# Expert-score selection in the last FFN phase: one PSUM tensor for all banks, the clamped last score replicated beside the dense scores, and the output accumulator moved within its bank

A Trainium2 kernel in raw Bass, reviewed for correctness before it was run.

## The reference

~~~python
import numpy as np
import jax
import jax.numpy as jnp
def _softmax(x, axis=-1):
    return jax.nn.softmax(x, axis=axis)
def _gelu(x):
    return jax.nn.gelu(x, approximate=True)
def _silu(x):
    return jax.nn.silu(x)
def _sigmoid(x):
    return jax.nn.sigmoid(x)
def _layernorm(x, axis=-1, eps=1e-05):
    m = jnp.mean(x, axis=axis, keepdims=True)
    v = jnp.var(x, axis=axis, keepdims=True)
    return (x - m) / jnp.sqrt(v + eps)
def _scatter_add(tgt, idx, src, axis=0):
    return tgt.at[idx].add(src)
def _segment_sum(src, seg, n):
    return jax.ops.segment_sum(src, seg, n)
kernel_name = 'mk_xattn_ffn_d2_seqx_r8_f35d84'
def setup_inputs(seed: int=0):
    np.random.seed(seed)
    _w = jnp.asarray
    def _rec_inputs():
        import jax
        import jax.numpy as jnp
        _rk = jax.random.key(seed)
        x = -0.0005207 + 1.001 * jax.random.normal(jax.random.fold_in(_rk, 1), (32, 128, 128), jnp.float32)
        _lenS = 128 - jax.random.randint(jax.random.fold_in(_rk, 7), (32,), 0, max(1, 128 // 4) + 1, jnp.int32)
        _lenS2 = 77 - jax.random.randint(jax.random.fold_in(_rk, 8), (32,), 0, max(1, 77 // 4) + 1, jnp.int32)
        _ctx_1024P = jax.random.normal(jax.random.fold_in(_rk, 11), (32, 16, 128), jnp.float32)
        _ctx_1024c = jax.random.dirichlet(jax.random.fold_in(_rk, 511), 0.3 * jnp.ones((16,), jnp.float32), (32, 77))
        _ctx_1024t = jnp.einsum('bsk,bkd->bsd', _ctx_1024c, _ctx_1024P)
        _ctx_1024t = _ctx_1024t * jax.lax.rsqrt(jnp.mean(jnp.square(_ctx_1024t)) + 1e-12) * 0.953939
        ctx_1024 = 2.81802e-05 + 1.00001 * (_ctx_1024t + 0.3 * jax.random.normal(jax.random.fold_in(_rk, 611), (32, 77, 128), jnp.float32))
        return (x, ctx_1024)
    x, ctx_1024 = _rec_inputs()
    def _L0_xattn_setup():
        import jax, jax.numpy as jnp
        import numpy as np
        E = 128
        H = 16
        D = E // H
        key = jax.random.key(seed)
        ks = jax.random.split(key, 12)
        B, Tq, Tk = (2, 128, 1024)
        s = 0.02
        return {'hidden_states': jax.random.normal(ks[0], (B, Tq, E), jnp.float32), 'key_value_states': jax.random.normal(ks[1], (B, Tk, E), jnp.float32), 'Wq': jax.random.normal(ks[2], (E, E), jnp.float32) * s, 'bq': jnp.zeros((E,), jnp.float32), 'Wk': jax.random.normal(ks[3], (E, E), jnp.float32) * s, 'bk': jnp.zeros((E,), jnp.float32), 'Wv': jax.random.normal(ks[4], (E, E), jnp.float32) * s, 'bv': jnp.zeros((E,), jnp.float32), 'Wo': jax.random.normal(ks[5], (E, E), jnp.float32) * s, 'bo': jnp.zeros((E,), jnp.float32), 'stride': 16}
    _L0_xattn_all = _L0_xattn_setup()
    _L0_xattn_in = {k: v for k, v in _L0_xattn_all.items() if k in ('Wq', 'bq', 'Wk', 'bk', 'Wv', 'bv', 'Wo', 'bo')}
    del _L0_xattn_all
    def _L0_ffn_setup():
        import jax, jax.numpy as jnp
        import numpy as np
        key = jax.random.key(seed)
        k1, k2, k3, k4 = jax.random.split(key, 4)
        B, T, M = (4, 256, 128)
        E, F = (16, 512)
        x = jax.random.normal(k1, (B, T, M), dtype=jnp.float32) * 0.02
        Wg = jax.random.normal(k2, (M, E), dtype=jnp.float32) * 0.02
        w1 = jax.random.normal(k3, (E, M, F), dtype=jnp.float32) * 0.02
        w2 = jax.random.normal(k4, (E, F, M), dtype=jnp.float32) * 0.02
        return {'x': x, 'Wg': Wg, 'w1': w1, 'w2': w2}
    _L0_ffn_all = _L0_ffn_setup()
    _L0_ffn_in = {k: v for k, v in _L0_ffn_all.items() if k in ('Wg', 'w1', 'w2')}
    del _L0_ffn_all
    def _L1_xattn_setup():
        import jax, jax.numpy as jnp
        import numpy as np
        B, T, D = (8, 256, 128)
        key = jax.random.key(seed)
        kq, kk, kv = jax.random.split(key, 3)
        return {'query': jax.random.normal(kq, (B, T, D), dtype=jnp.float32), 'key': jax.random.normal(kk, (B, T, D), dtype=jnp.float32), 'value': jax.random.normal(kv, (B, T, D), dtype=jnp.float32)}
    _L1_xattn_all = _L1_xattn_setup()
    _L1_xattn_in = {k: v for k, v in _L1_xattn_all.items() if k in ()}
    del _L1_xattn_all
    def _L1_ffn_setup():
        import jax, jax.numpy as jnp
        import numpy as np
        B, T, H = (2, 256, 128)
        I = 512
        HEADS = 4
        RET = 128
        NUM_EXPERTS = 512
        NUM_KEYS = 64
        K = 8
        key = jax.random.key(seed)
        ks = jax.random.split(key, 7)
        return {'hidden_states': jax.random.normal(ks[0], (B, T, H), jnp.float32), 'W_up': jax.random.normal(ks[1], (I, H), jnp.float32) * 0.02, 'W_down': jax.random.normal(ks[2], (H, I), jnp.float32) * 0.02, 'W_q': jax.random.normal(ks[3], (HEADS * RET, H), jnp.float32) * 0.02, 'keys': jax.random.normal(ks[4], (HEADS, NUM_KEYS, 2, RET // 2), jnp.float32) * 0.02, 'down_embed': jax.random.normal(ks[5], (NUM_EXPERTS, H), jnp.float32) * 0.02, 'up_embed': jax.random.normal(ks[6], (NUM_EXPERTS, H), jnp.float32) * 0.02}
    _L1_ffn_all = _L1_ffn_setup()
    _L1_ffn_in = {k: v for k, v in _L1_ffn_all.items() if k in ('W_up', 'W_down', 'W_q', 'keys', 'down_embed', 'up_embed')}
    del _L1_ffn_all
    return {'x': x, 'ctx_1024': ctx_1024, 'L0_xattn_Wq': _L0_xattn_in['Wq'], 'L0_xattn_bq': _L0_xattn_in['bq'], 'L0_xattn_Wk': _L0_xattn_in['Wk'], 'L0_xattn_bk': _L0_xattn_in['bk'], 'L0_xattn_Wv': _L0_xattn_in['Wv'], 'L0_xattn_bv': _L0_xattn_in['bv'], 'L0_xattn_Wo': _L0_xattn_in['Wo'], 'L0_xattn_bo': _L0_xattn_in['bo'], 'L0_ffn_Wg': _L0_ffn_in['Wg'], 'L0_ffn_w1': _L0_ffn_in['w1'], 'L0_ffn_w2': _L0_ffn_in['w2'], 'L1_ffn_W_up': _L1_ffn_in['W_up'], 'L1_ffn_W_down': _L1_ffn_in['W_down'], 'L1_ffn_W_q': _L1_ffn_in['W_q'], 'L1_ffn_keys': _L1_ffn_in['keys'], 'L1_ffn_down_embed': _L1_ffn_in['down_embed'], 'L1_ffn_up_embed': _L1_ffn_in['up_embed']}
def reference(x, ctx_1024, L0_xattn_Wq, L0_xattn_bq, L0_xattn_Wk, L0_xattn_bk, L0_xattn_Wv, L0_xattn_bv, L0_xattn_Wo, L0_xattn_bo, L0_ffn_Wg, L0_ffn_w1, L0_ffn_w2, L1_ffn_W_up, L1_ffn_W_down, L1_ffn_W_q, L1_ffn_keys, L1_ffn_down_embed, L1_ffn_up_embed):
    import jax
    import jax.numpy as jnp
    def _L0_xattn_ref(hidden_states, key_value_states, Wq, bq, Wk, bk, Wv, bv, Wo, bo, stride):
        import jax, jax.numpy as jnp
        import numpy as np
        E = 128
        H = 16
        D = E // H
        B, Tq, _ = hidden_states.shape
        Tk = key_value_states.shape[1]
        scaling = D ** (-0.5)
        Q = (hidden_states @ Wq.T + bq).reshape(B, Tq, H, D).transpose(0, 2, 1, 3)
        K = (key_value_states @ Wk.T + bk).reshape(B, Tk, H, D).transpose(0, 2, 1, 3)
        V = (key_value_states @ Wv.T + bv).reshape(B, Tk, H, D).transpose(0, 2, 1, 3)
        m = Tk // stride
        idx = jnp.arange(H)[:, None] + stride * jnp.arange(m)[None, :]
        gather = idx[None, :, :, None]
        Kg = jnp.take_along_axis(K, gather, axis=2)
        Vg = jnp.take_along_axis(V, gather, axis=2)
        scores = jnp.einsum('bhqd,bhkd->bhqk', Q, Kg) * scaling
        attn = jax.nn.softmax(scores, axis=-1)
        out = jnp.einsum('bhqk,bhkd->bhqd', attn, Vg)
        out = out.transpose(0, 2, 1, 3).reshape(B, Tq, E)
        return out @ Wo.T + bo
    def _L0_ffn_ref(x, Wg, w1, w2):
        import jax, jax.numpy as jnp
        import numpy as np
        d = x.shape[-1]
        xr = x.reshape(-1, d)
        S = xr.shape[0]
        E = Wg.shape[1]
        C = (S + E - 1) // E
        gate = jax.nn.softmax(xr @ Wg, axis=-1)
        idx = jnp.argmax(gate, axis=1)
        gates_s = jnp.take_along_axis(gate, idx[:, None], axis=1)[:, 0]
        onehot = jax.nn.one_hot(idx, E, dtype=jnp.int32)
        loc = jnp.sum((jnp.cumsum(onehot, axis=0) - 1) * onehot, axis=1)
        valid = loc < C
        loc_pad = jnp.minimum(loc, C)
        dispatched = jnp.zeros((E, C + 1, d), dtype=x.dtype).at[idx, loc_pad].set(xr)
        dispatched = dispatched[:, :C]
        h = jax.nn.relu(jnp.einsum('ecm,emf->ecf', dispatched, w1))
        expert_out = jnp.einsum('ecf,efm->ecm', h, w2)
        gathered = expert_out[idx, jnp.minimum(loc, C - 1)]
        combined = gathered * (gates_s * valid.astype(x.dtype))[:, None]
        return combined.reshape(x.shape)
    def _L1_xattn_ref(query, key, value):
        import jax, jax.numpy as jnp
        import numpy as np
        B, T, D = (8, 256, 128)
        d = query.shape[-1]
        scores = jnp.einsum('bqd,bkd->bqk', query, key) * d ** (-0.5)
        tril = jnp.tril(jnp.ones((query.shape[1], key.shape[1]), dtype=bool))
        scores = jnp.where(tril, scores, -jnp.inf)
        attn = jax.nn.softmax(scores, axis=-1)
        return jnp.einsum('bqk,bkd->bqd', attn, value)
    def _L1_ffn_ref(hidden_states, W_up, W_down, W_q, keys, down_embed, up_embed):
        import jax, jax.numpy as jnp
        import numpy as np
        B, T, H = (2, 256, 128)
        I = 512
        HEADS = 4
        RET = 128
        NUM_EXPERTS = 512
        NUM_KEYS = 64
        K = 8
        b, t, hd = hidden_states.shape
        h, nk, _, n = keys.shape
        q = jnp.einsum('btd,ed->bte', hidden_states, W_q)
        q = q.reshape(b, t, 2, h, n).transpose(2, 0, 1, 3, 4)
        sim = jnp.einsum('pbthn,hkpn->pbthk', q, keys)
        scores_xy, idx_xy = jax.lax.top_k(sim, K)
        sx, sy = (scores_xy[0], scores_xy[1])
        ix, iy = (idx_xy[0], idx_xy[1])
        all_scores = (sx[..., :, None] + sy[..., None, :]).reshape(b, t, h, K * K)
        all_idx = (ix[..., :, None] * nk + iy[..., None, :]).reshape(b, t, h, K * K)
        scores, pk = jax.lax.top_k(all_scores, K)
        indices = jnp.take_along_axis(all_idx, pk, axis=-1)
        de = down_embed[indices]
        ue = up_embed[indices]
        w = jax.nn.silu(jnp.einsum('btd,bthkd->bthk', hidden_states, de) * jax.nn.softmax(scores, axis=-1))
        experts_states = jnp.einsum('bthk,bthkd->btd', w, ue)
        dense = jnp.einsum('bti,di->btd', jax.nn.silu(jnp.einsum('btd,id->bti', hidden_states, W_up)), W_down)
        return dense + experts_states
    x = x + _L0_xattn_ref(_layernorm(x, axis=-1), ctx_1024, L0_xattn_Wq, L0_xattn_bq, L0_xattn_Wk, L0_xattn_bk, L0_xattn_Wv, L0_xattn_bv, L0_xattn_Wo, L0_xattn_bo, 16)
    x = x + _L0_ffn_ref(_layernorm(x, axis=-1), L0_ffn_Wg, L0_ffn_w1, L0_ffn_w2)
    x = x + _L1_xattn_ref(_layernorm(x, axis=-1), ctx_1024, ctx_1024)
    x = x + _L1_ffn_ref(_layernorm(x, axis=-1), L1_ffn_W_up, L1_ffn_W_down, L1_ffn_W_q, L1_ffn_keys, L1_ffn_down_embed, L1_ffn_up_embed)
    return x
_drawn_inputs = setup_inputs
def setup_inputs(seed=0):
    import zlib
    import numpy as np
    out = dict(_drawn_inputs(seed))
    spreads = {'L0_xattn_bq': (0.0, 0.8),
     'L0_xattn_bk': (0.0, 0.8),
     'L0_xattn_bv': (0.0, 0.401),
     'L0_xattn_bo': (0.0, 0.1)}
    factors = {'L0_xattn_Wq': 8.0,
     'L0_xattn_Wk': 8.0,
     'L0_ffn_Wg': 8.0,
     'L0_ffn_w1': 8.0,
     'L0_ffn_w2': 8.0,
     'L1_ffn_W_q': 8.0,
     'L1_ffn_keys': 8.0,
     'L1_ffn_down_embed': 8.0,
     'L1_ffn_up_embed': 7.226}
    for name, (base, spread) in spreads.items():
        noise = np.random.default_rng([zlib.crc32(name.encode()), seed]).standard_normal(out[name].shape)
        drawn = base * np.exp(spread * noise) if base else spread * noise
        out[name] = jnp.asarray(drawn.astype(out[name].dtype))
    for name, factor in factors.items():
        out[name] = (out[name] * factor).astype(out[name].dtype)
    return out
~~~

## The kernel before

This version passed the check below.

Parts that the change does not touch are left out, as marked.

~~~python
from contextlib import ExitStack
import numpy as np
import concourse.bass as bass
from concourse import mybir
F32 = mybir.dt.float32
BF16 = mybir.dt.bfloat16
U32 = mybir.dt.uint32
ALU = mybir.AluOpType
ACT = mybir.ActivationFunctionType
AXX = mybir.AxisListType.X
P = 128
D = 128
NT = 32
BT = 4
TT = 2 * BT
NB = NT // BT
NI = NB // 2
TK = 77
HEADS_A = 16
DH = D // HEADS_A
KJ = TK // HEADS_A
KA = KJ * HEADS_A
NE = 16
CAP = NT * P // NE
F = 512
FC = F // P
NBUF = 4
HP = 4
NK = 64
TOP = 8
PE_N = 512
XI = PE_N // NK
LATE = 4
SUMS = TOP + (TOP - 1) * LATE
DENSE = XI * NK
WIDE = DENSE + SUMS
ROOM = WIDE + SUMS
HD = 1
LAST_HEADS = (1, 2, 3, 0)
EPS = 1e-5
MASKED = -1e30
DUMP = NT * P
class Steps:
    def __init__(self, eng, sem):
        self.eng, self.sem, self.n = eng, sem, 0
    def turn(self):
        self.eng.sem_clear(self.sem)
        self.n = 0
    def mark(self, ins):
        ins.then_inc(self.sem, 1)
        self.n += 1
        return self.n
    def need(self, n):
        self.eng.wait_ge(self.sem, n)
    def __call__(self, ins):
        self.need(self.mark(ins))
def program(nc, a):
    with ExitStack() as ctx:
        def sb(name, shape, dt=F32):
            return ctx.enter_context(nc.sbuf_tensor(f"{name}_sb", shape, dt))
        def sem(name):
            return ctx.enter_context(nc.semaphore(name))
        bank = [ctx.enter_context(nc.psum_tensor(f"bank{n}", [P, 512], F32)) for n in range(8)]
        two = range(2)
        x_all = sb("x_all", [P, NT, D])
        ctx_nat = sb("ctx_nat", [TK, NT, D])
        ctx_t = sb("ctx_t", [P, NT, TK])
        ident = sb("ident", [P, P])
        head_mask = sb("head_mask", [P, KA])
        before = sb("before", [P, P], BF16)
        ones_bf = sb("ones_bf", [P, P], BF16)
        causal = sb("causal", [P, TK])
        expert_less = sb("expert_less", [P, NE])
        centre = sb("centre", [P, P])
        dump_row = sb("dump_row", [P, NT])
        minus_half = sb("minus_half", [P, TT])
        eps1 = sb("eps1", [P, 1])
        eps_d = sb("eps_d", [P, 1])
        arena = sb("arena", [P, 4, HP * ROOM])
        vv = [arena[:, p, :].rearrange("p (h w) -> p h w", h=HP) for p in two]
        pp = [arena[:, 2 + p, 0:HP * WIDE].rearrange("p (h w) -> p h w", h=HP) for p in two]
        zeros = arena[:, 2, 0:1024]
        he = [arena[:, 0, p * FC * CAP:(p + 1) * FC * CAP].rearrange("p (c s) -> p c s", c=FC) for p in two]
        xe = [arena[:, 1, b * CAP:(b + 1) * CAP].rearrange("p (s d) -> p s d", s=2) for b in range(NBUF)]
        xe_t = [arena[:, 1, (NBUF + p) * CAP:(NBUF + p + 1) * CAP] for p in two]
        ye = [arena[:, 1, (NBUF + 2 + p) * CAP:(NBUF + 3 + p) * CAP].rearrange("p (s d) -> p s d", s=2) for p in two]
        xh_t = [arena[:, 3, p * BT * P:(p + 1) * BT * P].rearrange("p (b t) -> p b t", b=BT) for p in two]
        wq = sb("wq", [P, D])
        wk_t = sb("wk_t", [P, D])
        wv_t = sb("wv_t", [P, D])
# ... lines 91 to 98 left out
        w_up_t = sb("w_up_t", [P, F])
        w_down_t = sb("w_down_t", [P, FC, D])
        down_t = sb("down_t", [P, PE_N])
        up_e = sb("up_e", [P, FC, D])
        wq1 = sb("wq1", [P, HP, D])
        keys1 = sb("keys1", [P, HP, NK])
# ... lines 105 to 135 left out
        w1 = [sb(f"w1_{b}", [P, F]) for b in range(NBUF)]
        w2 = [sb(f"w2_{b}", [P, FC, D]) for b in range(NBUF)]
        made_row = sb("made_row", [P, NT], U32)
        yg = [sb(f"yg{p}", [P, BT, D]) for p in two]
# ... lines 140 to 147 left out
        x3_t = sb("x3_t", [P, NT, P])
        first = [sb(f"first{p}", [P, HP, 3 * TOP]) for p in two]
        sim_y = [sb(f"sim_y{p}", [P, HP - 1, NK]) for p in two]
        picked_all = sb("picked", [P, 2, HP * WIDE])
        picked = [picked_all[:, p, :].rearrange("p (h w) -> p h w", h=HP) for p in two]
        made_x = picked_all[:, :, :].rearrange("p o w -> p (o w)")[:, 0:NT * D].rearrange("p (n d) -> p n d", n=NT)
        xt = [sb(f"xt{p}", [P, P]) for p in two]
        h1 = [sb(f"h1{p}", [P, FC, P]) for p in two]
        near = [sb(f"near{p}", [P, HP, 3 * TOP]) for p in two]
        best = [sb(f"best{p}", [P, HP, TOP]) for p in two]
        bexp = [sb(f"bexp{p}", [P, HP, TOP]) for p in two]
        bsum = [sb(f"bsum{p}", [P, HP]) for p in two]
        w_t = [sb(f"w_t{p}", [P, FC, P]) for p in two]
        wts_kv, wts_a, wts_d, wts_z, ctx_in = map(sem, "wts_kv wts_a wts_d wts_z ctx_in".split())
        held, cleared = sem("held"), sem("cleared")
# ... lines 163 to 167 left out
         sc_mm, shift_ready, exp_ready, attn_ready, at_mm, at_ready, o_mm, x1_ready, xh_ready, xht_mm, xht_ready,
         lg_mm, lshift_ready, lexp_ready, oh_ready, carry_ready, loc_mm, loc_read, loc_ready, rows_ready, wg_mm, wg_ready) = map(sem, (
            "stat1_ready rstd1_ready stat2_ready rstd2_ready xn_ready xnt_mm xnt_ready kv_mm km_ready vm_ready g_mm g_ready u_mm u_ready "
            "sc_mm shift_ready exp_ready attn_ready at_mm at_ready o_mm x1_ready xh_ready xht_mm xht_ready "
            "lg_mm lshift_ready lexp_ready oh_ready carry_ready loc_mm loc_read loc_ready rows_ready wg_mm wg_ready").split())
        scattered = [[sem(f"scattered{n}{p}") for p in two] for n in two]
        w_in = [sem(f"w_in{b}") for b in range(NBUF)]
        xe_in = [sem(f"xe_in{b}") for b in range(NBUF)]
        xet_mm, xet_ready, h_mm, h_lo, h_hi, y_mm, y_ready = map(sem, "xet_mm xet_ready h_mm h_lo h_hi y_mm y_ready".split())
        y_out = [sem(f"y_out{p}") for p in two]
        made_row_ready = sem("made_row_ready")
        gathered = [sem(f"gathered{n}") for n in range(NB)]
        cc_mm, cc_ready = sem("cc_mm"), sem("cc_ready")
        (x2_ready, cstat2_ready, crstd2_ready, cstat3_ready, crstd3_ready, cxnt_mm, cxnt_ready, csc_mm, cmax_ready, cbias_ready, cexp_ready, cpt_mm,
         cpt_ready, co_mm, x3_ready, croot3_ready) = map(sem, (
            "x2_ready cstat2_ready crstd2_ready cstat3_ready crstd3_ready cxnt_mm cxnt_ready csc_mm cmax_ready cbias_ready cexp_ready cpt_mm "
            "cpt_ready co_mm x3_ready croot3_ready").split())
        (down_mm, xt3_mm, xt3_ready, cxh_ready, sim_mm, sim_ready, score_mm, up_mm, h1_ready, near_ready, vv_ready,
         best_ready, own_ready, bexp_ready, norm_ready, pp_ready, picked_ready, weighed, silu_ready, tail_ready, wt_mm,
         out_mm, x4_ready) = map(sem, (
            "down_mm xt3_mm xt3_ready cxh_ready sim_mm sim_ready score_mm up_mm h1_ready near_ready vv_ready "
            "best_ready own_ready bexp_ready norm_ready pp_ready picked_ready weighed silu_ready tail_ready wt_mm "
            "out_mm x4_ready").split())
        xt_in = [sem(f"xt_in{p}") for p in two]
        wt_ready = [sem(f"wt_ready{p}") for p in two]
        def sims(p):
            return bank[4 * p + 1][:, :].rearrange("p (s h k) -> p s h k", s=2, h=HP)
        def top_y(p):
            return sims(p)[:, 0][:, :, 0:TOP]
        def most(p):
            return sims(p)[:, 0][:, :, TOP]
        stored = [sem(f"stored{p}") for p in two]
        ctx_row = ctx_t[:, :, :].rearrange("p n k -> p (n k)")
        pieces = [(lo, min(lo + 512, NT * TK)) for lo in range(0, NT * TK, 512)]
        block = ctx.enter_context(nc.Block())
        FIRST = 0
        def load_expert(eng, e, b):
            eng.dma_start(w1[b][:, :], a["w1"][bass.ds(e, 1), :, :].rearrange("o m f -> m (o f)")).then_inc(w_in[b], 16)
            eng.dma_start(w2[b][:, :, :], a["w2"][bass.ds(e, 1), :, :].rearrange("o (c f) m -> f (o c) m", c=FC)
                          ).then_inc(w_in[b], 16)
        x_rows = a["x"].rearrange("b t d -> t b d")
        out_rows = a["out"].rearrange("b t d -> t b d")
        def begin(eng, sems, by=1):
            for s in sems:
                eng.sem_inc(s, by)
        def hold(eng, s, value):
            eng.wait_ge(s, value)
            eng.sem_inc(held, 1)
        @block.sync
        def _(sp):
            begin(sp, (*x_in, *xe_in, *y_out, *xt_in), 16)
            def load_blocks(i):
                for p in two:
                    sp.wait_ge(x_in[p], 16 + 32 * i)
                    sp.dma_start(x_all[:, bass.ds(i * TT + p * BT, BT), :],
# ... lines 223 to 229 left out
            for b in range(NBUF):
                load_expert(sp, b, b)
            sp.dma_start(ctx_nat[:, :, :], a["ctx"].rearrange("b k d -> k b d")).then_inc(ctx_in, 16)
            for t, src in ((w_up_t[:, :], a["w_up_t"]), (w_down_t[:, :, :], a["w_down_t"].rearrange("(c i) d -> i c d", c=FC)),
                           (down_t[:, :], a["down_t"]), (up_e[:, :, :], a["up_e"].rearrange("(c i) d -> i c d", c=FC))):
                sp.dma_start(t, src).then_inc(wts_d, 16)
            with sp.Fori(2, NI) as i:
# ... lines 237 to 240 left out
            def load_slots(i, b):
                sp.wait_ge(xe_in[b], 16 + 16 * i)
                sp.dma_start(xe[b][:, :, :],
                             a["slots"][bass.ds(i * NBUF * CAP + b * CAP, CAP), :].rearrange("(s p) d -> p s d", p=P)
                             ).then_inc(xe_in[b], 16)
            def experts(i, more):
                for b in range(NBUF):
                    if more:
                        sp.wait_ge(xet_mm, 1 + NBUF * i + b + 1)
                        load_slots(i + 1, b)
                    sp.wait_ge(y_ready, 1 + NBUF * i + b + 1)
                    sp.dma_start(a["made"][bass.ds(i * NBUF * CAP + b * CAP, CAP), :].rearrange("(s p) d -> p s d", p=P),
                                 ye[b % 2][:, :, :]).then_inc(y_out[b % 2], 16)
                    if more:
                        load_expert(sp, i * NBUF + NBUF + b, b)
            for b in range(NBUF):
# ... lines 257 to 266 left out
            def store_d(i):
                for p in two:
                    sp.wait_ge(x4_ready, 1 + 2 * i + p + 1)
                    sp.dma_start(out_rows[:, bass.ds(i * 2 + p, 1), :],
                                 x_all[:, bass.ds(i * 2 + p, 1), :]).then_inc(stored[p], 16)
# ... lines 272 to 283 left out
        def _(pool):
# ... lines 285 to 310 left out
            def roots1(i):
# ... lines 312 to 316 left out
                step(pool.tensor_tensor(nb[:, :], mv[:, :, 0], rstd[:, :], ALU.mult))
                pool.tensor_scalar(nb[:, :], nb[:, :], -1.0, None, ALU.mult).then_inc(rstd1_ready, 1)
            def roots2(i):
                pool.wait_ge(stat2_ready, 2 * i + 2)
# ... lines 321 to 324 left out
                step(pool.tensor_tensor(nb2[:, :], mv2[:, :, 0], rstd2[:, :], ALU.mult))
                pool.tensor_scalar(nb2[:, :], nb2[:, :], -1.0, None, ALU.mult).then_inc(rstd2_ready, 1)
            def counts(i):
                pool.wait_ge(oh_ready, i + 1)
# ... lines 329 to 331 left out
                pool.wait_ge(loc_mm, i + 1)
                pool.tensor_tensor(carry[:, :], carry[:, :], oh_sums[:, 0, :], ALU.add).then_inc(carry_ready, 1)
            def rows(i):
                tiles = slice(i * TT, i * TT + TT)
# ... lines 336 to 376 left out
            def biases3(g):
# ... lines 378 to 381 left out
                step(pool.tensor_tensor(cnb[p][:, :], cmv3[p][:, :, 0], crstd[p][:, :], ALU.mult))
                pool.tensor_scalar(cnb[p][:, :], cnb[p][:, :], -1.0, None, ALU.mult).then_inc(crstd3_ready, 1)
            for p in two:
                pool.wait_ge(y_out[p], 16 + 16 * (NE // 2))
# ... lines 386 to 394 left out
            def sums(i, p):
                pool.wait_ge(near_ready, 2 * i + p + 1)
                pool.tensor_tensor(vv[p][:, 0:HP - 1, 0:DENSE].rearrange("p h (i j) -> p h i j", i=XI),
                                   near[p][:, 0:HP - 1, TOP:2 * TOP].unsqueeze(3).broadcast_to([P, HP - 1, XI, NK]),
                                   sim_y[p][:, :, :].unsqueeze(2).broadcast_to([P, HP - 1, XI, NK]),
                                   ALU.add).then_inc(vv_ready, 1)
            def weigh(i, p):
                pool.wait_ge(pp_ready, 2 * i + p + 1)
                pool.wait_ge(picked_ready, 1 + 2 * i + p + 1)
                pool.tensor_tensor(pp[p][:, :, :], pp[p][:, :, :], picked[p][:, :, :], ALU.mult).then_inc(weighed, 1)
            with pool.Fori(0, NT // 2 - 1) as i:
                sums(i, 0)
# ... lines 407 to 412 left out
            pool.wait_ge(pp_ready, NT)
            pool.wait_ge(picked_ready, 1 + NT)
            for h in LAST_HEADS:
                pool.tensor_tensor(pp[1][:, h, :], pp[1][:, h, :], picked[1][:, h, :], ALU.mult).then_inc(weighed, 1)
        @block.scalar
        def _(act):
# ... lines 419 to 427 left out
            def copy(done, dst, src):
                act.activation(dst, src, ACT.Copy).then_inc(done, 1)
            def normalise(first, dst, scale, bias, done):
                for t in range(BT):
                    ins = act.activation(dst[:, t, :], x_all[:, first + t, :], ACT.Identity,
# ... lines 433 to 467 left out
            def choice_exps(i):
                act.wait_ge(lshift_ready, i + 1)
                act.activation(lexp[:, :, :], lexp[:, :, :], ACT.Exp).then_inc(lexp_ready, 1)
            def turn(i, j, more):
                exps(i, 0)
                if j is not None:
# ... lines 474 to 596 left out
            def best_exps(i):
                for p in two:
                    act.wait_ge(best_ready, 1 + 2 * i + p + 1)
                    act.activation(bexp[p][:, :, :], best[p][:, :, :], ACT.Exp).then_inc(bexp_ready, 1)
            def exps(i, p):
                act.wait_ge(best_ready, 1 + 2 * i + p + 1)
# ... lines 603 to 605 left out
                act.wait_ge(own_ready, 2 * i + p + 1)
                act.activation(pp[p][:, :, :], vv[p][:, :, 0:WIDE], ACT.Exp).then_inc(pp_ready, 1)
            def silus(i, p):
                act.wait_ge(norm_ready, 2 * i + p + 1)
# ... lines 610 to 613 left out
            def weights_out(i, p):
                act.wait_ge(wt_mm, 2 * i + p + 1)
                copy(wt_ready[p], w_t[p][:, :, :], bank[4 * p][:, :].rearrange("p (c t) -> p c t", c=FC))
            def turn(i, j, more):
                if j is not None:
                    silus(j, 1)
# ... lines 620 to 651 left out
        def _(pe):
# ... lines 653 to 674 left out
            def tokens_t(i, p):
# ... lines 676 to 680 left out
                ins.then_inc(xnt_mm, 1)
            def scores(i, p):
                pe.wait_ge(xnt_ready, 2 * i + p + 1)
                pe.wait_ge(g_ready, 2 * i + p + 1)
# ... lines 685 to 720 left out
            def places(i):
# ... lines 722 to 730 left out
                pe.matmul(o.rearrange("p (b e) -> p b e", b=TT), ones_bf[:, :],
                          carry[:, :].unsqueeze(1).broadcast_to([P, TT, NE]), start=False, stop=True).then_inc(loc_mm, 1)
            pe.wait_ge(wts_kv, 64)
            keys_values(0, 0)
# ... lines 735 to 741 left out
            tokens_t(0, 1)
            def turn(i, j, more):
                scores(i, 0)
                if j is not None:
# ... lines 746 to 823 left out
            def tokens_t(g):
# ... lines 825 to 829 left out
                ins.then_inc(cxnt_mm, 1)
            def scores(g):
                p = g % 2
                pe.wait_ge(cxnt_ready, g + 1)
# ... lines 834 to 863 left out
            tokens_t(0)
            scores(0)
            tokens_t(1)
            probabilities_t(0)
            scores(1)
            for g in range(NB - 1):
                attention(g)
                if g:
                    last_tokens_t(g - 1)
                if g + 2 < NB:
                    tokens_t(g + 2)
                probabilities_t(g + 1)
                if g + 2 < NB:
                    scores(g + 2)
            attention(NB - 1)
            last_tokens_t(NB - 2)
            pe.wait_ge(wts_d, 64)
            def keys(i):
                for p in two:
                    pe.wait_ge(xt_in[p], 32 + 16 * i)
                    pe.wait_ge(best_ready, 1 + 2 * i - 2 + p + 1 if i is not FIRST else 1)
                    pe.matmul(bank[4 * p + 1][:, :], xt[p][:, :], z1[:, :], start=True, stop=True).then_inc(sim_mm, 1)
            def up(i, p):
                pe.wait_ge(h1_ready, 1 + 2 * i - 2 + p + 1 if i is not FIRST else 1)
                for c in range(FC):
                    ins = pe.matmul(bank[4 * p][:, c * P:(c + 1) * P], w_up_t[:, c * P:(c + 1) * P], xt[p][:, :],
                                    start=True, stop=True)
                ins.then_inc(up_mm, 1)
            def scores(i, p):
                pe.wait_ge(picked_ready, 1 + 2 * i - 2 + p + 1 if i is not FIRST else 1)
                pe.matmul(bank[4 * p + 2][:, :], xt[p][:, :], down_t[:, :], start=True, stop=True).then_inc(score_mm, 1)
            def down(i, p):
                pe.wait_ge(h1_ready, 1 + 2 * i + p + 1)
                pe.wait_ge(x4_ready, 1 + 2 * i - 2 + p + 1 if i is not FIRST else 1)
                for c in range(FC):
                    pe.matmul(bank[4 * p + 3][:, 0:D], h1[p][:, c, :], w_down_t[:, c, :], start=c == 0, stop=False)
            def back(j, p, more=True):
                pe.wait_ge(tail_ready, 2 * j + p + 1)
                if more:
                    pe.wait_ge(h1_ready, 1 + 2 * j + 2 + p + 1)
                for c in range(FC):
                    for h in range(HP):
                        n = P - 1 if c == FC - 1 and h > 0 else P
                        ins = pe.matmul(bank[4 * p][0:n, c * P:(c + 1) * P], pp[p][:, h, c * P:c * P + n], ident[:, :],
                                        is_transpose=True, start=h == 0, stop=h == HP - 1)
                ins.then_inc(wt_mm, 1)
            def add_experts(j, p):
                pe.wait_ge(wt_ready[p], 1 + j + 1)
                for c in range(FC):
                    ins = pe.matmul(bank[4 * p + 3][:, 0:D], w_t[p][:, c, :], up_e[:, c, :], start=False, stop=c == FC - 1)
                ins.then_inc(out_mm, 1)
            def turn(i, j, more):
                if j is not None:
                    back(j, 0)
                    back(j, 1)
                if more:
                    keys(i + 1)
                if j is not None:
                    add_experts(j, 0)
                    add_experts(j, 1)
                for p in two:
                    down(i, p)
                    if more:
                        scores(i + 1, p)
                        up(i + 1, p)
            pe.wait_ge(cmax_ready, NB)
            keys(FIRST)
            for p in two:
                scores(FIRST, p)
            for p in two:
                up(FIRST, p)
            last_tokens_t(NB - 1)
            pe.wait_ge(xt3_ready, NB)
            turn(FIRST, None, True)
            with pe.Fori(1, NT // 2 - 1) as i:
                turn(i, i - 1, True)
            turn(NT // 2 - 1, NT // 2 - 2, False)
            back(NT // 2 - 1, 0, more=False)
            pe.wait_ge(cleared, 1)
            for n, h in enumerate(LAST_HEADS):
                pe.wait_ge(silu_ready, NT + n)
                for c in range(FC):
                    if h == 0 and c == FC - 1:
                        pe.wait_ge(tail_ready, NT)
                    rows = P - 1 if c == FC - 1 and h > 0 else P
                    ins = pe.matmul(bank[4][0:rows, c * P:(c + 1) * P], pp[1][:, h, c * P:c * P + rows], ident[:, :],
                                    is_transpose=True, start=False, stop=n == HP - 1, skip_group_check=True)
            ins.then_inc(wt_mm, 1)
            for p in two:
                add_experts(NT // 2 - 1, p)
        @block.vector
        def _(dve):
            begin(dve, (y_ready, x4_ready, best_ready, picked_ready))
            step = Steps(dve, dve_steps)
            def own_tile(i, p, t):
                return x_all[:, i * TT + p * BT + t, :]
            def own_statistics(i, p, bn, mv, done):
                for t in range(BT):
                    ins = dve.bn_stats(bn[:, p * BT + t, :], own_tile(i, p, t))
                step(ins)
                for t in range(BT):
                    ins = dve.bn_aggr(mv[:, p * BT + t, :], bn[:, p * BT + t, :])
                ins.then_inc(done, 1)
            def statistics1(i, p):
                if i:
                    dve.wait_ge(rstd1_ready, i)
                hold(dve, x_in[p], 16 + 32 * i + 32)
                own_statistics(i, p, bn, mv, stat1_ready)
            def keys_values(i, p):
                dve.wait_ge(kv_mm, 2 * i + p + 1)
                if i:
                    dve.wait_ge(sc_mm, 2 * (i - 1) + p + 1)
                    dve.wait_ge(u_mm, 2 * (i - 1) + p + 1)
                kv = bank[p][:, :].rearrange("p (v b k) -> p v b k", v=2, b=BT)
                for v, (dst, bias, done) in enumerate(((km, bk, km_ready), (vm, bv, vm_ready))):
                    dve.scalar_tensor_tensor(out=dst[p][:, :, :], in0=kv[:, v], scalar=bias[:, 0:1],
                                             in1=head_mask[:, :].unsqueeze(1).broadcast_to([P, BT, KA]),
                                             op0=ALU.add, op1=ALU.mult).then_inc(done, 1)
            def values(i, p):
                dve.wait_ge(u_mm, 2 * i + p + 1)
                if i:
                    dve.wait_ge(o_mm, 2 * (i - 1) + p + 1)
                dve.scalar_tensor_tensor(out=uv[p][:, :, :], in0=bo_rows[:, :].unsqueeze(1).broadcast_to([KA, BT, D]),
                                         scalar=1.0 / HEADS_A,
                                         in1=bank[p][0:KA, :].rearrange("p (b d) -> p b d", b=BT),
                                         op0=ALU.mult, op1=ALU.add).then_inc(u_ready, 1)
            def shift(i, p):
                dve.wait_ge(sc_mm, 2 * i + p + 1)
# ... lines 992 to 996 left out
                dve.tensor_tensor(attn[p][:, :, :].rearrange("p b (j h) -> p b j h", j=KJ), s,
                                  m.unsqueeze(2).broadcast_to([P, BT, KJ, HEADS_A]), ALU.subtract).then_inc(shift_ready, 1)
            def divide(i, p):
                dve.wait_ge(exp_ready, 2 * i + p + 1)
                s = attn[p][:, :, :].rearrange("p b (j h) -> p b j h", j=KJ)
                m = ssum[p][:, :].rearrange("p (b h) -> p b h", b=BT)
                step(dve.tensor_reduce(m, s.rearrange("p b j h -> p b h j"), AXX, ALU.add))
                step(dve.reciprocal(ssum[p][:, :], ssum[p][:, :]))
                dve.tensor_tensor(s, s, m.unsqueeze(2).broadcast_to([P, BT, KJ, HEADS_A]), ALU.mult).then_inc(attn_ready, 1)
            def add_attention(i, p):
                blk = x_all[:, i * TT + p * BT:i * TT + p * BT + BT, :]
                dve.wait_ge(o_mm, 2 * i + p + 1)
                dve.tensor_tensor(blk, blk, bank[4 + p][:, :].rearrange("p (b d) -> p b d", b=BT), ALU.add).then_inc(x1_ready, 1)
            def statistics2(i, p):
                if i:
# ... lines 1012 to 1014 left out
            def choices(i):
                lg = bank[7][:, 0:TT * NE].rearrange("p (b e) -> p b e", b=TT)
                numbers = expert_less[:, :].unsqueeze(1).broadcast_to([P, TT, NE])
                dve.wait_ge(lg_mm, 2 * i + 2)
                if i:
# ... lines 1020 to 1028 left out
            def choice_shift(i):
# ... lines 1030 to 1032 left out
                dve.tensor_tensor(lexp[:, :, :], logit[:, :, :], rstd2[:, :].unsqueeze(2).broadcast_to([P, TT, NE]),
                                  ALU.mult).then_inc(lshift_ready, 1)
            def locations(i):
                dve.wait_ge(loc_mm, i + 1)
# ... lines 1037 to 1039 left out
                dve.tensor_tensor(place[:, :, :], onehot[:, :, :],
                                  bank[7][:, 256:256 + TT * NE].rearrange("p (b e) -> p b e", b=TT),
                                  ALU.mult).then_inc(loc_read, 1)
                dve.wait_ge(loc_read, i + 1)
                dve.tensor_reduce(loc[:, :], place[:, :, :], AXX, ALU.add).then_inc(loc_ready, 1)
            def gates(i):
                dve.wait_ge(lexp_ready, i + 1)
# ... lines 1047 to 1049 left out
                step(dve.tensor_tensor(gate[:, i * TT:i * TT + TT], lsum[:, :], valid[:, :], ALU.mult))
            def turn(i, j, more):
                shift(i, 0)
                if j is not None:
# ... lines 1054 to 1080 left out
            dve.wait_ge(wts_a, 16 * 5)
            dve.tensor_copy(bq_rows[:, :], bq[:, :].broadcast_to([P, P])).then_inc(wg_ready, 1)
            keys_values(0, 0)
            keys_values(0, 1)
# ... lines 1085 to 1150 left out
            def biases(g):
                p = g % 2
                dve.wait_ge(crstd2_ready, g + 1)
                dve.wait_ge(cmax_ready, g + 1)
                dve.tensor_tensor(cbias[p][:, :], cmax[p][:, :], cscale[p][:, :], ALU.mult).then_inc(cbias_ready, 1)
            def shares(g):
                p = g % 2
                dve.wait_ge(cexp_ready, g + 1)
                step(dve.reciprocal(csum[p][:, :], csum[p][:, :]))
            def add_attention(g):
                p = g % 2
                dve.wait_ge(co_mm, g + 1)
                for t in range(BT):
                    n = g * BT + t
                    ins = dve.scalar_tensor_tensor(out=tile(n), in0=bank[4 * p + 3][:, t * D:(t + 1) * D],
                                                   scalar=csum[p][:, t:t + 1], in1=tile(n), op0=ALU.mult, op1=ALU.add)
                ins.then_inc(x3_ready, 1)
            step.turn()
# ... lines 1169 to 1190 left out
            def near_tops(i, p):
                hold(dve, sim_ready, 2 * i + p + 1)
                for h in range(HP):
                    ins = dve.max(first[p][:, h, 0:TOP], sims(p)[:, 0, h, 0:NK - XI])
                step(ins)
                for h in range(HP):
                    ins = dve.max(top_y(p)[:, h, :], sims(p)[:, 1, h, :])
                for h in range(HP):
                    ins = dve.max(first[p][:, h, 2 * TOP:3 * TOP], first[p][:, h, 0:2 * TOP])
                step(ins)
                step(dve.tensor_tensor(most(p), first[p][:, :, 2 * TOP], top_y(p)[:, :, 0], ALU.add))
                dve.tensor_tensor(near[p][:, :, :], first[p][:, :, :], most(p).unsqueeze(2).broadcast_to([P, HP, 3 * TOP]),
                                  ALU.subtract).then_inc(near_ready, 1)
            def own_sums(i, p):
                dve.wait_ge(near_ready, 2 * i + p + 1)
                dve.tensor_tensor(vv[p][:, HP - 1, 0:DENSE].rearrange("p (i j) -> p i j", i=XI),
                                  near[p][:, HP - 1, TOP:2 * TOP].unsqueeze(2).broadcast_to([P, XI, NK]),
                                  sims(p)[:, 1, HP - 1, :].unsqueeze(1).broadcast_to([P, XI, NK]),
                                  ALU.add).then_inc(own_ready, 1)
            def best_pairs(i, p):
                dve.wait_ge(near_ready, 2 * i + p + 1)
                top = top_y(p)
                dst = vv[p][:, :, DENSE:ROOM].rearrange("p h (s w) -> p h s w", s=2)
                firsts = near[p][:, :, :].rearrange("p h (s k) -> p h s k", s=3)[:, :, 0:3:2]
                dve.tensor_tensor(dst[:, :, :, 0:TOP], firsts[:, :, :, 0:1].broadcast_to([P, HP, 2, TOP]),
                                  top.unsqueeze(2).broadcast_to([P, HP, 2, TOP]), ALU.add)
                for s in two:
                    ins = dve.tensor_tensor(dst[:, :, s, TOP:SUMS].rearrange("p h (r c) -> p h r c", c=LATE),
                                            firsts[:, :, s, 1:TOP].unsqueeze(3).broadcast_to([P, HP, TOP - 1, LATE]),
                                            top[:, :, 0:LATE].unsqueeze(2).broadcast_to([P, HP, TOP - 1, LATE]), ALU.add)
                step(ins)
                for h in range(HP):
                    ins = dve.max(best[p][:, h, :], vv[p][:, h, WIDE:ROOM])
                ins.then_inc(best_ready, 1)
            def pick(i, p):
                got = bank[4 * p + 2]
                dve.wait_ge(best_ready, 1 + 2 * i + p + 1)
                dve.wait_ge(vv_ready, 2 * i + p + 1)
                dve.wait_ge(own_ready, 2 * i + p + 1)
                dve.wait_ge(score_mm, 2 * i + p + 1)
                for lo, hi, scores in ((DENSE, WIDE, got[:, PE_N - 1:PE_N].broadcast_to([P, SUMS])), (0, DENSE, got[:, :])):
                    for h in range(HP):
                        ins = dve.scalar_tensor_tensor(out=picked[p][:, h, lo:hi], in0=vv[p][:, h, lo:hi],
                                                       scalar=best[p][:, h, TOP - 1:TOP], in1=scores,
                                                       op0=ALU.is_ge, op1=ALU.mult)
                ins.then_inc(picked_ready, 1)
            def norms(i, p):
                dve.wait_ge(bexp_ready, 2 * i + p + 1)
                step(dve.tensor_reduce(bsum[p][:, :], bexp[p][:, :, :], AXX, ALU.add))
                dve.reciprocal(bsum[p][:, :], bsum[p][:, :]).then_inc(norm_ready, 1)
            def tail(j, p, last=None):
                dve.wait_ge(silu_ready, 2 * j + p + 1 if last is None else NT + HP - 1)
                dve.tensor_reduce(pp[p][:, 0, PE_N - 1:PE_N], pp[p][:, :, PE_N - 1:WIDE], mybir.AxisListType.XY, ALU.add
                                  ).then_inc(tail_ready, 1)
            def result(j, p):
                dve.wait_ge(out_mm, 2 * j + p + 1)
                xs = x_all[:, bass.ds(2 * j + p, 1), :].rearrange("p o d -> p (o d)")
                dve.tensor_tensor(xs, xs, bank[4 * p + 3][:, 0:D], ALU.add).then_inc(x4_ready, 1)
            def turn(i, j, more):
                step.turn()
                best_pairs(i, 1)
                if j is not None:
                    tail(j, 1)
                pick(i, 0)
                norms(i, 0)
                pick(i, 1)
                if j is not None:
                    result(j, 0)
                norms(i, 1)
                if j is not None:
                    result(j, 1)
                if more:
                    near_tops(i + 1, 0)
                    own_sums(i + 1, 0)
                    best_pairs(i + 1, 0)
                tail(i, 0)
                if more:
                    near_tops(i + 1, 1)
                    own_sums(i + 1, 1)
            step.turn()
            near_tops(0, 0)
            own_sums(0, 0)
            best_pairs(0, 0)
            near_tops(0, 1)
            own_sums(0, 1)
            turn(0, None, True)
            with dve.Fori(1, NT // 2 - 1) as i:
                turn(i, i - 1, True)
            turn(NT // 2 - 1, NT // 2 - 2, False)
            dve.wait_ge(h1_ready, 1 + NT)
            dve.memset(bank[4][:, :], 0.0).then_inc(cleared, 1)
# ... lines 1282 to 1284 left out
def kernel(**inputs):
# ... lines 1286 to 1290 left out
    arrays = {
        "x": i["x"], "ctx": i["ctx_1024"], "ctx_t": i["ctx_1024"].transpose(2, 0, 1),
        "wq": i["L0_xattn_Wq"], "wk_t": i["L0_xattn_Wk"].T, "wv_t": i["L0_xattn_Wv"].T, "wo_t": i["L0_xattn_Wo"].T,
        "bq": i["L0_xattn_bq"], "bk": i["L0_xattn_bk"], "bv": i["L0_xattn_bv"], "bo": i["L0_xattn_bo"],
        "wg": i["L0_ffn_Wg"], "w1": i["L0_ffn_w1"], "w2": i["L0_ffn_w2"],
        "w_up_t": i["L1_ffn_W_up"].T, "w_down_t": i["L1_ffn_W_down"].T, "w_q": i["L1_ffn_W_q"], "keys": keys,
        "down_t": i["L1_ffn_down_embed"].T, "up_e": i["L1_ffn_up_embed"],
    }
    arrays = {name: np.ascontiguousarray(value) for name, value in arrays.items()}
    nc = bacc.Bacc("TRN2", target_bir_lowering=False, num_devices=1)
    args = {name: nc.dram_tensor(name, value.shape, F32, kind="ExternalInput").ap() for name, value in arrays.items()}
    args["out"] = nc.dram_tensor("out", (NT, P, D), F32, kind="ExternalOutput").ap()
    args["slots"] = nc.dram_tensor("slots", (DUMP + NT * P, D), F32, kind="Internal").ap()
    args["made"] = nc.dram_tensor("made", (NE * CAP, D), F32, kind="Internal").ap()
    program(nc, args)
    return run_bass_kernel_spmd(nc, [arrays], core_ids=[0]).results[0]["out"]
~~~

## The change

The change makes `pick` use one vector instruction per head instead of two. A second small matmul replicates the score of the last expert into the first 36 columns of the bank after the dense scores. A single 548-column read then covers both parts. The FFN accumulator moves to columns 128 to 255 of that same bank, and the tensor engine gains waits on `picked_ready` so that it does not write the bank while it is being read.

~~~diff
--- before.py
+++ after.py
@@ -59,9 +59,10 @@
         def sb(name, shape, dt=F32):
             return ctx.enter_context(nc.sbuf_tensor(f"{name}_sb", shape, dt))
         def sem(name):
             return ctx.enter_context(nc.semaphore(name))
-        bank = [ctx.enter_context(nc.psum_tensor(f"bank{n}", [P, 512], F32)) for n in range(8)]
+        banks = ctx.enter_context(nc.psum_tensor("banks", [P, 8 * 512], F32))
+        bank = [banks[:, n * 512:(n + 1) * 512] for n in range(8)]
         two = range(2)
         x_all = sb("x_all", [P, NT, D])
         ctx_nat = sb("ctx_nat", [TK, NT, D])
         ctx_t = sb("ctx_t", [P, NT, TK])
@@ -191,8 +192,12 @@
         xt_in = [sem(f"xt_in{p}") for p in two]
         wt_ready = [sem(f"wt_ready{p}") for p in two]
         def sims(p):
             return bank[4 * p + 1][:, :].rearrange("p (s h k) -> p s h k", s=2, h=HP)
+        def scores_of(p):
+            return banks[:, (4 * p + 2) * 512:(4 * p + 2) * 512 + WIDE]
+        def results(p):
+            return bank[4 * p + 3][:, P:P + D]
         def top_y(p):
             return sims(p)[:, 0][:, :, 0:TOP]
         def most(p):
             return sims(p)[:, 0][:, :, TOP]
@@ -890,14 +895,20 @@
                                     start=True, stop=True)
                 ins.then_inc(up_mm, 1)
             def scores(i, p):
                 pe.wait_ge(picked_ready, 1 + 2 * i - 2 + p + 1 if i is not FIRST else 1)
-                pe.matmul(bank[4 * p + 2][:, :], xt[p][:, :], down_t[:, :], start=True, stop=True).then_inc(score_mm, 1)
+                pe.matmul(bank[4 * p + 2][:, :], xt[p][:, :], down_t[:, :], start=True, stop=True)
+            def last_scores(p, first=False):
+                pe.matmul(bank[4 * p + 3][:, 0:SUMS], xt[p][:, :], down_t[:, PE_N - 1:PE_N].broadcast_to([P, SUMS]),
+                          start=first, stop=True, skip_group_check=True).then_inc(score_mm, 1)
             def down(i, p):
                 pe.wait_ge(h1_ready, 1 + 2 * i + p + 1)
-                pe.wait_ge(x4_ready, 1 + 2 * i - 2 + p + 1 if i is not FIRST else 1)
+                if i is not FIRST:
+                    pe.wait_ge(x4_ready, 1 + 2 * i - 2 + p + 1)
+                else:
+                    pe.wait_ge(picked_ready, 1 + p + 1)
                 for c in range(FC):
-                    pe.matmul(bank[4 * p + 3][:, 0:D], h1[p][:, c, :], w_down_t[:, c, :], start=c == 0, stop=False)
+                    pe.matmul(results(p), h1[p][:, c, :], w_down_t[:, c, :], start=c == 0, stop=False)
             def back(j, p, more=True):
                 pe.wait_ge(tail_ready, 2 * j + p + 1)
                 if more:
                     pe.wait_ge(h1_ready, 1 + 2 * j + 2 + p + 1)
@@ -906,12 +917,14 @@
                         n = P - 1 if c == FC - 1 and h > 0 else P
                         ins = pe.matmul(bank[4 * p][0:n, c * P:(c + 1) * P], pp[p][:, h, c * P:c * P + n], ident[:, :],
                                         is_transpose=True, start=h == 0, stop=h == HP - 1)
                 ins.then_inc(wt_mm, 1)
-            def add_experts(j, p):
+            def add_experts(j, p, more=True):
                 pe.wait_ge(wt_ready[p], 1 + j + 1)
+                if more:
+                    pe.wait_ge(picked_ready, 1 + 2 * j + 2 + p + 1)
                 for c in range(FC):
-                    ins = pe.matmul(bank[4 * p + 3][:, 0:D], w_t[p][:, c, :], up_e[:, c, :], start=False, stop=c == FC - 1)
+                    ins = pe.matmul(results(p), w_t[p][:, c, :], up_e[:, c, :], start=False, stop=c == FC - 1)
                 ins.then_inc(out_mm, 1)
             def turn(i, j, more):
                 if j is not None:
                     back(j, 0)
@@ -924,17 +937,19 @@
                 for p in two:
                     down(i, p)
                     if more:
                         scores(i + 1, p)
+                        last_scores(p)
                         up(i + 1, p)
             pe.wait_ge(cmax_ready, NB)
             keys(FIRST)
             for p in two:
                 scores(FIRST, p)
-            for p in two:
-                up(FIRST, p)
             last_tokens_t(NB - 1)
             pe.wait_ge(xt3_ready, NB)
+            for p in two:
+                last_scores(p, first=True)
+                up(FIRST, p)
             turn(FIRST, None, True)
             with pe.Fori(1, NT // 2 - 1) as i:
                 turn(i, i - 1, True)
             turn(NT // 2 - 1, NT // 2 - 2, False)
@@ -949,9 +964,9 @@
                     ins = pe.matmul(bank[4][0:rows, c * P:(c + 1) * P], pp[1][:, h, c * P:c * P + rows], ident[:, :],
                                     is_transpose=True, start=False, stop=n == HP - 1, skip_group_check=True)
             ins.then_inc(wt_mm, 1)
             for p in two:
-                add_experts(NT // 2 - 1, p)
+                add_experts(NT // 2 - 1, p, more=False)
         @block.vector
         def _(dve):
             begin(dve, (y_ready, x4_ready, best_ready, picked_ready))
             step = Steps(dve, dve_steps)
@@ -1222,18 +1237,16 @@
                 for h in range(HP):
                     ins = dve.max(best[p][:, h, :], vv[p][:, h, WIDE:ROOM])
                 ins.then_inc(best_ready, 1)
             def pick(i, p):
-                got = bank[4 * p + 2]
                 dve.wait_ge(best_ready, 1 + 2 * i + p + 1)
                 dve.wait_ge(vv_ready, 2 * i + p + 1)
                 dve.wait_ge(own_ready, 2 * i + p + 1)
                 dve.wait_ge(score_mm, 2 * i + p + 1)
-                for lo, hi, scores in ((DENSE, WIDE, got[:, PE_N - 1:PE_N].broadcast_to([P, SUMS])), (0, DENSE, got[:, :])):
-                    for h in range(HP):
-                        ins = dve.scalar_tensor_tensor(out=picked[p][:, h, lo:hi], in0=vv[p][:, h, lo:hi],
-                                                       scalar=best[p][:, h, TOP - 1:TOP], in1=scores,
-                                                       op0=ALU.is_ge, op1=ALU.mult)
+                for h in range(HP):
+                    ins = dve.scalar_tensor_tensor(out=picked[p][:, h, :], in0=vv[p][:, h, 0:WIDE],
+                                                   scalar=best[p][:, h, TOP - 1:TOP], in1=scores_of(p),
+                                                   op0=ALU.is_ge, op1=ALU.mult)
                 ins.then_inc(picked_ready, 1)
             def norms(i, p):
                 dve.wait_ge(bexp_ready, 2 * i + p + 1)
                 step(dve.tensor_reduce(bsum[p][:, :], bexp[p][:, :, :], AXX, ALU.add))
@@ -1244,9 +1257,9 @@
                                   ).then_inc(tail_ready, 1)
             def result(j, p):
                 dve.wait_ge(out_mm, 2 * j + p + 1)
                 xs = x_all[:, bass.ds(2 * j + p, 1), :].rearrange("p o d -> p (o d)")
-                dve.tensor_tensor(xs, xs, bank[4 * p + 3][:, 0:D], ALU.add).then_inc(x4_ready, 1)
+                dve.tensor_tensor(xs, xs, results(p), ALU.add).then_inc(x4_ready, 1)
             def turn(i, j, more):
                 step.turn()
                 best_pairs(i, 1)
                 if j is not None:
~~~

## The check

The check is the build for the chip, then a run in the instruction-level simulator with its race detector on. The run must end, and the outputs must be finite and agree with the reference within bounds. The ways it can end:

A. it passes
B. a data race: two accesses to the same memory (SBUF, PSUM or DRAM) that nothing orders, a PSUM bank conflict among them
C. a semaphore race: a wait that different increments can meet, or an increment or clear that is not ordered with a wait and can change what the wait sees
D. deadlock or hang: instructions wait on each other for ever, whether the build finds the cycle, the simulator stops, or the run times out
E. NaN or inf turns up in an output or on the way
F. wrong values: finite, but they differ from the reference by more than the check allows
G. a read of memory that was never written or still holds another tile's data, or an access out of bounds
H. the build refuses the kernel: no space, an operand or instruction that the hardware rules do not allow, or a check of the builder such as low-precision accumulation
I. the chip stops the program with an error

## The review, before the run

**Layout.** `SUMS` = 8 + 7·4 = 36, `DENSE` = 512 and `WIDE` = 548. `scores_of(p)` covers all of bank 4p+2 and columns 0–35 of bank 4p+3. `results(p)` covers columns 128–255, so the two are disjoint. The `banks` tensor takes 16 KiB per partition, the same PSUM as the eight old tensors. Each matmul output stays inside one bank. The Trainium skill's "Advanced Engine Details and Errata" allows one instruction to read several PSUM banks. `pick` has one PSUM tensor input, and its shapes agree at [P, 548].

**Accumulate bits, bank 4p+3.** Two groups now share this bank. The Trainium skill's "PSUM — Partial Sum Buffer" says a start clears the bits of the whole 2 KiB bank over the written quadrants, and leaves the data.
- First trip: `last_scores(p, first=True)` starts and writes 0–35. `down(FIRST, p)` then starts on 128–255 and clears the bits of 0–35.
- The next `last_scores(p)` has start False, finds clear bits and overwrites. It clears nothing, so the sum from `down` survives.
- `add_experts` then adds to 128–255, where the bits are set. Every later trip but the last repeats down, last_scores, add_experts.

**Writes against reads, bank 4p+3.**
- `pick(i,p)` reads 0–35. The next PE write to the bank is `add_experts(i-1,p)`, which waits for `1 + 2 * j + 2 + p + 1` = 1+2i+p+1, exactly the count after `pick(i,p)`.
- On the first trip there is no `add_experts`. `down(FIRST,p)` waits `picked_ready` ≥ 2+p instead, with the initial 1 included.
- `result(j,p)` reads 128–255. The next write is `down(j+1,p)`, which waits on `x4_ready`.
- `scores(i+1,p)` still waits on `picked_ready` for bank 4p+2.

**Counts.** `score_mm` rises once per tile, in the order p=0 then p=1, and now on the later of the two score matmuls. PE completes in order, so `pick`'s wait 2i+p+1 covers both. `picked_ready` still rises once per pick and ends at 33. `add_experts(14,p)` waits for 32+p, which turn 15 provides. The final pair passes `more=False`, so nothing waits past the end.

**Deadlock in the loop.** `pick(i,·)` needs keys and scores issued in PE turn i-1. It does not need `add_experts(i-1,·)`, and the shown `result` calls come after both picks. `down(i,0)` already depended on `pick(i,1)` through `x4_ready`, so no new cycle appears. On the first trip `scores(1,p)` already waited for the same pick.

**`xt[p]` reuse.** `last_scores` is a new reader of `xt[p]`. It always precedes `up` of the same tile, including in the preface. A reload that waits for `up_mm` or `h1_ready` therefore covers it. The SP lines are hidden, but `up` was already the last reader.

**Preface, the least trusted place.** `up(FIRST, p)` moved from before `last_tokens_t(NB - 1)` to after `pe.wait_ge(xt3_ready, NB)`. If the scalar engine handled `up_mm` of the first tiles before its last `xt3` copy, both engines would wait for ever. That code is not shown. The natural order finishes the copies of the attention phase first, but this is not closed by a visible line.

The position of `last_scores(first=True)` after that wait looks right. Banks 0, 1, 2, 4, 5 and 6 were already taken by keys, scores and up when `last_tokens_t(NB - 1)` ran in the old code. The transposes therefore most likely use 3/7, and the wait protects them.

**Group checks.** `last_scores` runs inside the open group of `down` and passes `skip_group_check=True`. `add_experts` does not, and relies on that group still counting as open. `pick` also reads the bank while that group is open. The hardware allows a synchronised read; a stricter check of the tool is a residual risk.

**Numerics and initialisation.** All 36 columns hold the same product as column 511, so the selected values are unchanged. The step-0 moving operand resembles the existing `carry` broadcast. No column is read unwritten.

Chances: A 0.69, B 0.04, C 0.01, D 0.12, E 0.01, F 0.04, G 0.02, H 0.06, I 0.01

Forecast: A

## The result

The version passed the check. It also gave the right result on a Trainium2 chip.

## An earlier try

An earlier version of this change failed with a data race:

~~~text
PsumBankConflict: PSUM bank conflict (core 0): PE WRITE(banks) and the earlier DVE READ(banks) both use PSUM bank 7, partitions 0-31, and nothing orders them: the earlier instruction is DVE instruction #500 and engine PE is only synchronized with DVE instructions through #495. Two engines may not access one 2048-byte PSUM bank within the same 32-partition quadrant at the same time, reads included and whether or not their bytes overlap (here partitions 0-127 on DVE and 0-127 on PE): the bank is one single-ported RAM per partition and the hardware does not arbitrate. On trn2 the NEFF runs to completion and NRT reports TRAINIUM_NC_ERROR_TYPE_PSUM_COLLISION (NRT_EXEC_COMPLETED_WITH_ERR, code 1004), a colliding read can return corrupted data and a colliding Activation or DVE write is mostly dropped; measured for every pairing of a PE write, an Activation read or write and a DVE read or write in one block, clean across quadrants and across banks. Order the two with a semaphore wait, or put them on different banks. (neuron-cc's scheduler fences such pairs, in a pass concourse does not run; Tile serializes the accesses to each PSUM bank.)
[cut]
~~~

From that version to this one:

~~~diff
--- before.py
+++ after.py
@@ -891,23 +891,27 @@
             def up(i, p):
                 pe.wait_ge(h1_ready, 1 + 2 * i - 2 + p + 1 if i is not FIRST else 1)
                 for c in range(FC):
                     ins = pe.matmul(bank[4 * p][:, c * P:(c + 1) * P], w_up_t[:, c * P:(c + 1) * P], xt[p][:, :],
                                     start=True, stop=True)
                 ins.then_inc(up_mm, 1)
             def scores(i, p):
                 pe.wait_ge(picked_ready, 1 + 2 * i - 2 + p + 1 if i is not FIRST else 1)
                 pe.matmul(bank[4 * p + 2][:, :], xt[p][:, :], down_t[:, :], start=True, stop=True)
+            def last_scores(p, first=False):
                 pe.matmul(bank[4 * p + 3][:, 0:SUMS], xt[p][:, :], down_t[:, PE_N - 1:PE_N].broadcast_to([P, SUMS]),
-                          start=True, stop=True).then_inc(score_mm, 1)
+                          start=first, stop=True, skip_group_check=True).then_inc(score_mm, 1)
             def down(i, p):
                 pe.wait_ge(h1_ready, 1 + 2 * i + p + 1)
-                pe.wait_ge(x4_ready, 1 + 2 * i - 2 + p + 1 if i is not FIRST else 1)
+                if i is not FIRST:
+                    pe.wait_ge(x4_ready, 1 + 2 * i - 2 + p + 1)
+                else:
+                    pe.wait_ge(picked_ready, 1 + p + 1)
                 for c in range(FC):
                     pe.matmul(results(p), h1[p][:, c, :], w_down_t[:, c, :], start=c == 0, stop=False)
             def back(j, p, more=True):
                 pe.wait_ge(tail_ready, 2 * j + p + 1)
                 if more:
                     pe.wait_ge(h1_ready, 1 + 2 * j + 2 + p + 1)
                 for c in range(FC):
                     for h in range(HP):
                         n = P - 1 if c == FC - 1 and h > 0 else P
@@ -928,27 +932,29 @@
                 if more:
                     keys(i + 1)
                 if j is not None:
                     add_experts(j, 0)
                     add_experts(j, 1)
                 for p in two:
                     down(i, p)
                     if more:
                         scores(i + 1, p)
+                        last_scores(p)
                         up(i + 1, p)
             pe.wait_ge(cmax_ready, NB)
             keys(FIRST)
             for p in two:
                 scores(FIRST, p)
-            for p in two:
-                up(FIRST, p)
             last_tokens_t(NB - 1)
             pe.wait_ge(xt3_ready, NB)
+            for p in two:
+                last_scores(p, first=True)
+                up(FIRST, p)
             turn(FIRST, None, True)
             with pe.Fori(1, NT // 2 - 1) as i:
                 turn(i, i - 1, True)
             turn(NT // 2 - 1, NT // 2 - 2, False)
             back(NT // 2 - 1, 0, more=False)
             pe.wait_ge(cleared, 1)
             for n, h in enumerate(LAST_HEADS):
                 pe.wait_ge(silu_ready, NT + n)
                 for c in range(FC):
~~~

## Why

**Bank 4p+3 between attention and the FFN.** This is where the earlier try most likely failed. In it, the SUMS matmul into bank 4p+3 was part of `scores`. `scores(FIRST, p)` ran before `last_tokens_t(NB - 1)` and before `pe.wait_ge(xt3_ready, NB)`.

At that point `add_attention` for g = NB−1 = 7 may still read `in0=bank[4 * p + 3][:, t * D:(t + 1) * D]`. With p = 7 % 2 = 1 this is bank 7, the bank in the message: a PE write against an earlier DVE read, with PE synchronised only through an earlier DVE instruction.

The message does not name the two lines. `down(FIRST, 1)` against `pick(0, 1)` would also meet on bank 7. However, unless the lines behind `h1_ready`, which are not shown, ordered that pair, the same fault would have met `down(FIRST, 0)` on bank 3 first, so the preface fits better; this is inference. In the final code `last_scores(p, first=True)` stands after the wait on `xt3_ready`, and the detector is silent.

**First `down` against first `pick`.** `pick` now reads columns 0–35 of bank 4p+3, so `down` needs the pick finished even though it writes columns 128–255. In the earlier try `down(FIRST, p)` waited for `x4_ready` ≥ 1, which the initial increment already met. Now it waits with `pe.wait_ge(picked_ready, 1 + p + 1)`. That is 2 and 3: the initial 1 plus picks (0,0) and (0,1). Both need `score_mm` only up to 2, and the preface supplies it, so this wait makes no cycle with the score matmuls.

**Later trips.** After `last_scores` for pair i, the next PE write to bank 4p+3 is `add_experts(i-1, p)`. Its wait is 1 + 2(i−1) + 2 + p + 1 = 2i+p+2. `pick(i,p)` is pick number 2i+p+1, plus the initial 1, so the wait is exact.

`down(i,p)` then waits for `x4_ready` ≥ 2i+p, which is the value after `result(i-1,p)`. `score_mm` sits on `last_scores`, which follows both the dense score matmul and `down` in PE order, so `pick` is ordered after all of them.

**End.** `add_experts(14, p)` waits for 32+p, and `picked_ready` ends at 33. The last pair would wait for 34+p without `more=False`, and PE would hang.

**Written bits.** Under the clearing rule that the review quotes, a start clears the bits of the whole bank. `down` starts with `start=c == 0`, which clears the bits of columns 0–35. `last_scores(p)` with start False therefore overwrites there and clears nothing. The sum in 128–255 keeps its bits, and `add_experts` adds to it.

The earlier try used `start=True` each time, and in every turn but the last that matmul came between `down` and `add_experts`. By that rule the dense part of those tiles would have been replaced instead of added to. Its race came first, so that outcome was not run.

The opposite slip, `first=False` in the preface, would depend on the bits that the attention phase left in columns 0–35. The flags of its matmuls are not shown, so whether the scores would overwrite stale data or be added to it cannot be told here (not run).

**Values.** All 36 columns hold the product with column `PE_N - 1`, as the old broadcast did, so `picked` is unchanged.

**Not settled.** No run removes one wait or one flag at a time. How `xt3_ready` follows `add_attention` on PE depends on lines left out above.

## On a chip

The version gave the right result on a Trainium2 chip. This supports both the 548-column PSUM read across two banks and the sharing of one bank by two groups. By the Trainium skill's "PSUM — Partial Sum Buffer" the chip does not guard the written bits and raises no error for them, so the comparison of values is the evidence there; one reported result does not cover every timing.

## The review in hindsight

The forecast was right. Two steps decided it: the trace of start flags in bank 4p+3 through down, last_scores and add_experts, and the count 1+2i+p+1 for `add_experts` against `pick(i,p)`. The review also saw why `down(FIRST, p)` needs `picked_ready`, one of the changes from the earlier try.

One step in the preface was incomplete. The review justified the place of `last_scores(first=True)` by inferring, from the banks already taken, that "The transposes therefore most likely use 3/7, and the wait protects them". Nothing shown contradicts that, but it left out a visible reader: `in0=bank[4 * p + 3][:, t * D:(t + 1) * D]` in `add_attention`, which for g = 7 reads bank 7. The earlier try's message names that bank and a DVE read, and this line fits both without the transposes.

The doubts over the moved `up(FIRST, p)` and over the group check were fairly marked as open, and the run closed both.

## What to carry to other kernels

When a new value is placed in spare columns of a PSUM bank, list every access to the whole bank again, including those of the phase before. Column ranges that do not overlap still collide within a quadrant when two engines access them and nothing orders the two. A start flag in such a bank clears the bits of every group in the quadrants it writes, so check that no other group there still has a partial sum to add to when that matmul runs, and that a group begun without the flag finds its bits clear or its columns zeroed. Count the new waits for the first and the last trip separately: an initial increment can satisfy a wait that then orders nothing, and a wait for the next trip's event must be dropped on the last.
